# A change to a kernel

A Trainium2 kernel in raw Bass. Each change is traced through the code before it is run; then its result is given, and at the end why.

## The inputs

From the reference program:

~~~python
kernel_name = 'mk_adaln_d1_jaxref_r4_8ba7d6'
~~~

The reference program's inputs, by name, type and shape:

~~~text
L0_attn_x: float32 [1, 4096, 256]
L0_attn_Wq: float32 [256, 256]
L0_attn_Wk: float32 [256, 256]
L0_attn_Wv: float32 [256, 256]
L0_attn_Wo: float32 [256, 256]
L0_ffn_ln_scale: float32 [256]
L0_ffn_ln_bias: float32 [256]
L0_ffn_attn_w: float32 [256, 256]
L0_ffn_attn_b: float32 [256]
L0_ffn_gate_w: float32 [8, 256]
L0_ffn_w1: float32 [8, 256, 1024]
L0_ffn_b1: float32 [8, 1024]
L0_ffn_w2: float32 [8, 1024, 256]
L0_ffn_b2: float32 [8, 256]
L0_ffn_next_w: float32 [256, 256]
L0_ffn_next_b: float32 [256]
L0_c: float32 [1, 256]
L0_wmod: float32 [256, 1536]
~~~

## The kernel

This version passes the check below. Parts that the changes do not touch are left out, as marked.

~~~python
from contextlib import ExitStack
import numpy as np
import concourse.bass as bass
from concourse import mybir
from concourse.alu_op_type import AluOpType as ALU
F32 = mybir.dt.float32
BF16 = mybir.dt.bfloat16
ACT = mybir.ActivationFunctionType
AX_X = mybir.AxisListType.X
P = 128
S = 4096
D = 256
HEADS = 16
HD = D // HEADS
QUADS = 4
JH = HEADS // QUADS
CW = 512
CHUNKS = S // CW
TILES = CW // P
HALF = D // P
PARTS = 3
Q_PART = (0, 1, 2, 0, 0, 1)
K_PART = (0, 1, 0, 1, 2, 0)
Q_RUNS = ((0, 0, 3), (3, 0, 1), (4, 0, 2))
K_RUNS = ((0, 0, 2), (2, 0, 3), (5, 0, 1))
KROWS = len(Q_PART) * HD
MROWS = PARTS * JH
VW = HD + 1
# ... lines 29 to 32 left out
EPS = 1e-5
FREE = 1
def first_step(c):
    return 2 * c * (c + 1)
STEPS = [(c, kb) for c in range(CHUNKS) for kb in range(TILES * (c + 1))]
NSTEPS = len(STEPS)
SBANKS = 3
# ... lines 40 to 43 left out
def late_turns(chunks, lag):
    out, due = [], []
    for c in chunks:
        for u in max_units(c):
            out.append(u)
            for d in list(due):
                d[1] -= 1
                if d[1] == 0:
                    out.append(("turn", d[0], 0, 0, 0))
# ... lines 53 to 104 stand in the diff
SIDE_N = len(SIDE_FLAT)
assert SIDE_N % 2 == 0
assert all(s < first_step(u[1]) or u[1] < AHEAD
           for s, step in enumerate(SIDE) for us in step for u in us if u[0] == "turn")
def slot_uses(slot):
    before = len([n for n in range(HEAD_N) if n % 2 == slot])
    return before, SIDE_N // 2
def count_units(kinds, until=None):
    return len([u for u in (SIDE_FLAT if until is None else SIDE_FLAT[:until]) if u[0] in kinds])
def build(nc, x, wqk, wvT, woT, lnsb, attnT, attnb, w1, b1, w2, b2, nextT, nextb, cvec, wmod,
          rope, ident, mask, later, lastones, out):
    parts = nc.dram_tensor("parts_scratch", [PARTS, 2, HD // 2, 2 * JH, QUADS, S], BF16, kind="Internal").ap()
    with ExitStack() as whole:
        def sem(name):
            return whole.enter_context(nc.semaphore(name))
        def keep(name, shape, dt=F32):
            return whole.enter_context(nc.sbuf_tensor(name, shape, dt))
        PS = whole.enter_context(nc.psum_tensor("banks", [P, 8 * 512], F32))
        def bank(b, n=1):
            return PS[:, b * 512:(b + n) * 512]
        id_f = keep("id_f", [P, P])
        mod_bc = keep("mod_bc", [P, 6 * D])
        mod_col = keep("mod_col", [P, 16])
        wo_g = keep("wo_g", [P, HALF, D])
        att_o = keep("att_o", [P, S // P, D])
# ... lines 130 to 135 left out
def begin(engine, *semaphores):
    for s in semaphores:
        engine.sem_inc(s, FREE)
def alone(engine, passed):
    engine.sem_inc(passed, 1)
# ... lines 141 to 147 left out
def project_block(nc, sem, bank, ctx, a, v_all):
    def sb(name, shape, dt=F32):
        return ctx.enter_context(nc.sbuf_tensor(name, shape, dt))
# ... lines 151 to 162 left out
    half_neg = sb("half_neg", [P, TILES])
    xs = sb("xs", [P, 2, TILES, D])
    stats = sb("stats", [P, 2, TILES, 6])
    mv = sb("mv", [P, 2, TILES, 2])
    var_e = sb("var_e", [P, 2, TILES])
    rstd = sb("rstd", [P, 2, TILES])
    xn = sb("xn", [P, TILES, D])
# ... lines 170 to 175 left out
    passed_dve, passed_pool, passed_sp = sem("passed_dve"), sem("passed_pool"), sem("passed_sp")
# ... lines 177 to 180 left out
    x_in = [sem("x_in0"), sem("x_in1")]
    cs_in = [sem("cs_in0"), sem("cs_in1")]
    st_done, mv_done, var_done, rstd_done, xn_done = (sem("st_done"), sem("mv_done"), sem("var_done"),
                                                      sem("rstd_done"), sem("xn_done"))
# ... lines 185 to 191 left out
    T_BANKS, V_BANKS, QK_BANKS = (0, 1), (2, 3), 4
    def slots(engine, front, back, loops=CHUNKS // 2 - 1):
        front(0, 0)
        with engine.Fori(0, loops) as i:
            for off in (1, 2):
                front(i, off)
                back(i, off - 1)
        for c in range(2 * loops + 1, CHUNKS + 1):
            if c < CHUNKS:
                front(c // 2, c % 2)
            back((c - 1) // 2, (c - 1) % 2)
# ... lines 203 to 206 left out
    with nc.Block() as block:
# ... lines 208 to 210 left out
            def load_x(i, off):
                if off >= 2:
                    sp.wait_ge(xn_done, TILES * (i * 2 + off - 1))
                    alone(sp, passed_sp)
                sp.dma_start(xs[:, off % 2, :, :],
                             a["x"][0, bass.ds((i * 2 + off) * CW, CW), :].rearrange("(t p) d -> p t d", p=P))\
                    .then_inc(x_in[off % 2], 16)
# ... lines 218 to 267 left out
            def inverse_std(i, off):
                pool.wait_ge(mv_done, TILES * (i * 2 + off + 1))
                if off >= 2:
                    pool.wait_ge(xn_done, TILES * (i * 2 + off - 1))
                alone(pool, passed_pool)
                nc.gpsimd.tensor_scalar(var_e[:, off % 2, :], mv[:, off % 2, :, 1], EPS, None, ALU.add)\
                    .then_inc(var_done, 1)
                pool.wait_ge(var_done, i * 2 + off + 1)
                nc.gpsimd.tensor_tensor(rstd[:, off % 2, :], var_e[:, off % 2, :], half_neg[:, :], ALU.pow)\
                    .then_inc(rstd_done, 1)
# ... lines 278 to 302 left out
            def moments(i, off):
                par = off % 2
                dve.wait_ge(x_in[par], 16 * (i + off // 2 + 1))
                for t in range(TILES):
                    nc.vector.bn_stats(stats[:, par, t, :], xs[:, par, t, :]).then_inc(st_done, 1)
                for t in range(TILES):
                    dve.wait_ge(st_done, TILES * (i * 2 + off) + t + 1)
                    alone(dve, passed_dve)
                    nc.vector.bn_aggr(mv[:, par, t, :], stats[:, par, t, :]).then_inc(mv_done, 1)
            def normalise(i, off):
                par = off % 2
                dve.wait_ge(rstd_done, i * 2 + off + 1)
                if off:
                    dve.wait_ge(hT_ps, HALF * (i * 2 + off))
                for t in range(TILES):
                    nc.vector.tensor_scalar(xn[:, t, :], xs[:, par, t, :], mv[:, par, t, 0:1],
                                            rstd[:, par, t:t + 1], ALU.subtract, ALU.mult).then_inc(xn_done, 1)
# ... lines 320 to 368 left out
                    nc.vector.tensor_tensor(a["wo_g"][:, h, :], w_o[:, h, :], a["mod_bc"][:, 2 * D:3 * D], ALU.mult)\
# ... lines 370 to 466 left out
        def _(pe):
# ... lines 468 to 476 left out
            def turn(i, off):
                pe.wait_ge(xn_done, TILES * (i * 2 + off + 1))
                if off:
                    pe.wait_ge(hT_ev, HALF * (i * 2 + off))
                for h in range(HALF):
                    for t in range(TILES):
                        mm = nc.tensor.transpose(bank(T_BANKS[h])[:, t * P:(t + 1) * P], xn[:, t, h * P:(h + 1) * P],
                                                 a["id_f"][:, :])
                    mm.then_inc(hT_ps, 1)
            def front(i, off):
# ... lines 487 to 501 left out
                for t in range(TILES):
                    for h in range(HALF):
                        mm = nc.tensor.matmul(bank(V_BANKS[t // 2])[:, (t % 2) * D:(t % 2 + 1) * D],
                                              hT[:, off % 2, h, t * P:(t + 1) * P], w_v[:, h, :],
                                              start=(h == 0), stop=(h == HALF - 1))
                    mm.then_inc(v_ps, 1)
# ... lines 508 to 520 left out
            for n in (1, 2):
                for h in range(HALF):
                    mm = nc.tensor.matmul(bank(n - 1), c_wide[:, h, :], w_m[:, h, n * 512:(n + 1) * 512],
                                          start=(h == 0), stop=(h == HALF - 1))
            mm.then_inc(mod_ps, 1)
            pe.wait_ge(qk_ev, 2 * CHUNKS)
            mod_columns(((2, 3), (3, 4)))
# ... lines 528 to 535 stand in the diff
    o_sb = sb("o_sb", [P, 2, CW])
    mask = sb("mask_sb", [P, CW])
    id_b = sb("id_b", [P, P], BF16)
    later_k = sb("later_k", [P, P], BF16)
    mx = sb("mx", [P, QRING, TILES, JH, CHUNKS])
    nm = sb("nm", [P, QRING, TILES * JH])
    nm_r = sb("nm_r", [P, QRING, TILES * JH])
    nm_p = sb("nm_p", [P, QRING, TILES * JH, PARTS], BF16)
    l_inv = sb("l_inv", [P, 2, TILES, JH, 1])
    score = [bank(n) for n in range(SBANKS)]
    pv = bank(3)
    side = [bank(4, 2), bank(6, 2)]
    PV_ROWS = 32
# ... lines 549 to 554 stand in the diff
    exp_done = [sem(f"exp_done{b}") for b in range(SBANKS)]
    pv_done = [sem(f"pv_done{b}") for b in range(2)]
    out_ev = sem("out_ev")
    side_done = sem("side_done")
# ... lines 559 to 570 left out
        before = len([m for m in range(HEAD_N) if m % 2 == slot_of(n, False)])
# ... lines 572 to 590 left out
    with nc.Block() as block:
        @block.sync
        def _(sp):
            def load_parts(to, heads, runs, g, c, done):
                rows = a["parts"][:, :, :, heads, bass.ds(g, 1), c * CW:(c + 1) * CW]\
                    .rearrange("n e d j o s -> (n e d) (j o) s")
                for block, part, blocks in runs:
                    sp.dma_start(to[block * HD:(block + blocks) * HD], rows[part * HD:(part + blocks) * HD])\
                        .then_inc(done, 16)
# ... lines 600 to 609 left out
            sp.dma_start(k_aug[KROWS:KROWS + MROWS, :, :], a["lastones"]).then_inc(consts_in, 16)
# ... lines 611 to 614 left out
            for r in range(AHEAD, CHUNKS):
# ... lines 616 to 618 left out
            with sp.Fori(0, QUADS) as g:
                for c in range(AHEAD, CHUNKS):
                    if c > AHEAD:
                        sp.wait_ge(st_done, FREE + g * UNITS + JH * first_step(c - QRING + 1))
                    else:
# ... lines 624 to 629 stand in the diff
                    load_queries((g + 1) % QUADS, c)
                for r in range(CHUNKS):
                    last = first_step(CHUNKS - 1) + r * TILES + TILES - 1
                    sp.wait_ge(st_done, FREE + g * UNITS + JH * (last + 1))
                    alone(sp, passed_sp)
                    load_keys((g + 1) % QUADS, r)
# ... lines 636 to 641 stand in the diff
        @block.tensor
        def _(pe):
            begin(pe, st_done, *pv_done)
            def key_loads(g, r):
                pe.wait_ge(k_in[r], (g + 1) * (16 * len(K_RUNS)))
            def side_unit(g, n, head):
                kind, c, t, kc, pair = HEAD_UNITS[n] if head else SIDE_FLAT[n]
                slot = side[slot_of(n, head)]
# ... lines 650 to 660 stand in the diff
                        mm = nc.tensor.transpose(
                            slot.bitcast(BF16)[KROWS:KROWS + MROWS, t * P:(t + 1) * P],
                            nm_p[:, c % QRING, t * JH:(t + 1) * JH, :].rearrange("p j n -> p (j n)"), id_b[:, :])
                else:
                    pe.wait_ge(out_ev, FREE + g * CHUNKS + c + 1)
                    for t in range(TILES):
                        mm = nc.tensor.transpose(slot[:, t * P:(t + 1) * P], o_sb[:, c % 2, t * P:(t + 1) * P],
                                                 a["id_f"][:, :])
                mm.then_inc(side_done, 1)
# ... lines 670 to 675 stand in the diff
                q0 = max(t, 0) * P
                if kb == 0:
                    pe.wait_ge(out_ev, FREE + g * CHUNKS + c)
                u = JH * s + JH - 1
# ... lines 680 to 682 left out
                for j in range(JH):
                    mm = nc.tensor.matmul(pv[32 * j:32 * j + VW, q0:CW], v_cur[:, kb, j, :],
                                          prob[:, s % 2, j, q0:CW], start=(kb == 0),
                                          stop=(kb == TILES * (c + 1) - 1), skip_group_check=True)
                mm.then_inc(pv_done[s % 2], 1)
# ... lines 688 to 695 left out
            with pe.Fori(0, QUADS) as g:
                n = 0
                for s, (c, kb) in enumerate(STEPS):
# ... lines 699 to 704 left out
                    for j in range(JH):
                        u = JH * s + j
                        pe.wait_ge(exp_done[u % SBANKS], FREE + g * (UNITS // SBANKS) + u // SBANKS)
                        mm = nc.tensor.matmul(score[u % SBANKS][:, q0:CW],
                                              k_aug[0:KROWS + MROWS, j, kb * P:(kb + 1) * P],
                                              q_aug[0:KROWS + MROWS, c % QRING, j, q0:CW], start=True, stop=True)
                        if t >= 0:
                            mm = nc.tensor.matmul(score[u % SBANKS][:, q0:q0 + P], id_b[:, :], later_k[:, :],
# ... lines 713 to 727 stand in the diff
                    n += 1
        @block.scalar
        def _(act):
            begin(act, out_ev, *exp_done, *rows_done)
            nc.scalar.activation(id_b[:, :], a["id_f"][:, :], ACT.Copy).then_inc(id_cast, 1)
            def turn(g, n, head):
                c = (HEAD_UNITS if head else SIDE_FLAT)[n][1]
                act.wait_ge(side_done, ready_count(n, head, g))
                slot = side[slot_of(n, head)]
                act.wait_ge(rows_done[c % 2], FREE + pairs(c, g, head) * 16)
                nc.scalar.activation(m_rows[KROWS:KROWS + MROWS, c % 2, :],
                                     slot.bitcast(BF16)[KROWS:KROWS + MROWS, 0:CW], ACT.Copy)\
                    .then_inc(side_free[slot_of(n, head)], 1)
# ... lines 741 to 746 left out
            def take_out(g, c):
                last = first_step(c + 1) - 1
                act.wait_ge(pv_done[last % 2], FREE + g * (NSTEPS // 2) + last // 2 + 1)
                act.wait_ge(linv_done, FREE + g * CHUNKS + c)
                nc.scalar.activation(o_sb[:, c % 2, :], pv, ACT.Copy).then_inc(out_ev, 1)
# ... lines 752 to 756 left out
            with act.Fori(0, QUADS) as g:
                n, turned = 0, None
                for s, (c, kb) in enumerate(STEPS):
                    t = kb - TILES * c
                    q0 = max(t, 0) * P
                    for j in range(JH):
                        u = JH * s + j
                        act.wait_ge(st_done, FREE + g * UNITS + u + 1)
                        if j == 0:
                            act.wait_ge(pv_done[s % 2], FREE + g * (NSTEPS // 2) + s // 2)
                        nc.scalar.activation(prob[:, s % 2, j, q0:CW], score[u % SBANKS][:, q0:CW], ACT.Exp,
# ... lines 768 to 781 stand in the diff
                    if unit[0] == "turn":
                        turn(g, n, False)
                        turned = n
                    n += 1
                if turned is not None:
                    spread(g, turned, False)
            for par in range(2):
                act.wait_ge(rows_done[par], FREE + 16 * (QUADS * (CHUNKS // 2) + len(range(par, AHEAD, 2))))
        @block.vector
        def _(dve):
# ... lines 792 to 794 left out
            def side_unit(g, n, head):
                kind, c, t, kc, pair = HEAD_UNITS[n] if head else SIDE_FLAT[n]
                if kind == "turn":
                    return
                dve.wait_ge(side_done, ready_count(n, head, g))
                if kind == "diag":
                    alone(dve, passed_dve)
                slot = side[slot_of(n, head)]
                free = side_free[slot_of(n, head)]
                if kind == "full":
                    nc.vector.tensor_reduce(mx[:, c % QRING, t, 2 * pair:2 * pair + 2, kc],
                                            slot.rearrange("p (j s) -> p j s", j=2), AX_X, ALU.max).then_inc(free, 1)
# ... lines 807 to 835 left out
        def _(pool):
# ... lines 837 to 851 left out
            def after_unit(g, n, head):
                kind, c, t, kc, pair = (HEAD_UNITS if head else SIDE_FLAT)[n]
# ... lines 854 to 860 left out
def feed(nc, sem, bank, a):
    with ExitStack() as ctx:
        x1 = ctx.enter_context(nc.sbuf_tensor("x1", [P, S // P, D], F32))
        xaT = ctx.enter_context(nc.sbuf_tensor("xaT", [P, HALF, S], F32))
        with ExitStack() as mine:
            mix_block(nc, sem, bank, mine, a, x1, xaT)
        with ExitStack() as mine:
            expert_block(nc, sem, bank, mine, a, x1, xaT)
def mix_block(nc, sem, bank, ctx, a, x1, xaT):
    def sb(name, shape, dt=F32):
        return ctx.enter_context(nc.sbuf_tensor(name, shape, dt))
    w_a = sb("w_a", [P, HALF, D])
    ab_col = sb("ab_col", [P, HALF])
    ln_col = sb("ln_col", [P, 2 * HALF])
    half_neg = sb("half_neg2", [P, TILES])
# ... lines 876 to 1063 stand in the diff
    w1_s = sb("w1_s", [P, 2, HALF, HID])
    w2_s = sb("w2_s", [P, 2, HK, D])
    b1_s = sb("b1_s", [P, 2, HK])
    b2_s = sb("b2_s", [P, 2, HALF])
    w_n = sb("w_n", [P, HALF, D])
# ... lines 1069 to 1073 left out
    w_in, passed_sp = sem("e_w_in"), sem("e_passed_sp")
# ... lines 1075 to 1079 left out
    HB = 4
    with nc.Block() as block:
        @block.sync
        def _(sp):
            begin(sp, *y_out)
            sp.dma_start(w_n[:, :, :], a["nextT"].rearrange("(h p) n -> p h n", p=P)).then_inc(w_in, 16)
            sp.dma_start(nb_bc[:, :], a["nextb"].rearrange("(a n) -> a n", a=1).broadcast_to([P, D])).then_inc(w_in, 16)
            def load(e, par):
                sp.dma_start(w1_s[:, par, :, :],
                             a["w1"][bass.ds(e, 1), :, :].rearrange("o (h p) n -> p (o h) n", p=P)).then_inc(w1_in[par], 16)
                sp.dma_start(b1_s[:, par, :], a["b1"][bass.ds(e, 1), :, :].rearrange("o p k -> p (o k)"))\
                    .then_inc(w1_in[par], 16)
                sp.dma_start(w2_s[:, par, :, :],
                             a["w2"][bass.ds(e, 1), :, :].rearrange("o (k p) n -> p (o k) n", p=P)).then_inc(w2_in[par], 16)
# ... lines 1094 to 1199 left out
    last = np.zeros((MROWS, JH, S), mybir.dt.np(BF16))
# ... lines 1201 to 1240 left out
~~~

## The check

Each version is built for the chip and then run in the instruction-level simulator with its race detector on. The run must end, and the outputs must be finite and agree with the reference within bounds. A version can fail by a data race, a semaphore race, a deadlock, NaN or inf, wrong values, a read of memory that it has not written, or a refusal by the build. The simulator fills memory that was never written with NaN and refuses most reads of bytes that still belong to an earlier tile.

## Change 1, to the kernel above

~~~diff
--- before.py
+++ after.py
@@ -53,52 +53,70 @@
                     due.remove(d)
         due.append([c, lag])
     return out + [("turn", d[0], 0, 0, 0) for d in due]
+QRING = 4
 AHEAD = 3
 HEAD_UNITS = late_turns(range(AHEAD), 4)
+PE_COLUMN = 0.42
+PV_COLUMN = 1.79
+STEP_LEAST = 1400
+TURNED = 3
+LAG = 3
+LAG_STEPS = 2
+BACKLOG = 1500
 def side_cost(unit):
     kind, c, t, kc, pair = unit
     if kind == "full":
-        return 125 + 2 * CW * 1.04
+        return 2 * CW * PE_COLUMN, 100 + 2 * CW * 1.02
     if kind == "diag":
-        return 2 * (125 + (t + 1) * P * 1.04)
-    return 400
+        return 2 * (t + 1) * P * PE_COLUMN, 2 * (75 + (t + 1) * P * 1.04)
+    return 400, (0 if kind == "turn" else 800)
 def earliest_step(unit, next_quad):
     kind, c, t, kc, pair = unit
     if kind == "norm":
         return min(first_step(c + 1) + 3, NSTEPS)
     if next_quad:
-        return first_step(CHUNKS - 1) + TILES * (max(kc, c if kind == "turn" else kc) + 1) + 3
+        return first_step(c + QRING + 1) + 3
     return first_step(c - AHEAD) + 2
 def side_units():
-    at = [[[] for _ in range(JH)] for _ in range(NSTEPS + 1)]
+    at = [[[] for _ in range(JH + 1)] for _ in range(NSTEPS + 1)]
     width = [min(CW, CW * (c + 1) - P * kb) for c, kb in STEPS]
-    begins = [sum(width[:s]) for s in range(NSTEPS + 1)]
+    place = [[w * PE_COLUMN] * JH + [max(w * PV_COLUMN, STEP_LEAST - w * JH * PE_COLUMN)] for w in width]
+    begins = [sum(sum(t) for t in place[:s]) for s in range(NSTEPS + 1)]
     queue = [(u, False) for u in late_turns(range(AHEAD, CHUNKS), LAG)] + [(u, True) for u in HEAD_UNITS]
     norms = [("norm", c, 0, 0, 0) for c in range(CHUNKS)]
-    due, work = [], 0
+    due, pe_work, dve_work = [], 0.0, 0.0
     for unit, next_quad in queue:
-        work += side_cost(unit)
+        pe_work, dve_work = pe_work + side_cost(unit)[0], dve_work + side_cost(unit)[1]
         if unit[0] == "turn":
-            due.append((begins[NSTEPS - 1 if next_quad else first_step(unit[1]) - TURNED], work))
-    done = credit = 0.0
+            last = NSTEPS - 1 if next_quad else first_step(unit[1]) - TURNED
+            due.append((begins[last] - LAG_STEPS * 2000, pe_work, dve_work))
+    base = pe_now = dve_now = pe_done = dve_done = 0.0
+    cut = 0
     for s in range(NSTEPS):
-        for j in range(JH):
-            now = begins[s] + width[s] * j / JH
-            pace = max([(w - done) / max(d - now, 1) for d, w in due if w > done], default=0)
-            credit = min(credit + pace * width[s] / JH, 2500)
-            if norms and s >= earliest_step(norms[0], False) and j == JH - 1:
-                at[s][j].append(norms.pop(0))
-                credit -= 400
-            while queue and s >= earliest_step(*queue[0]) and (credit > side_cost(queue[0][0]) or s == NSTEPS - 1
-                                                               and j == JH - 1 and len(queue) > 2):
-                unit = queue.pop(0)[0]
-                credit -= side_cost(unit)
-                done += side_cost(unit)
+        for j in range(JH + 1):
+            base += place[s][j]
+            pe_now += place[s][j]
+            while True:
+                if norms and s >= earliest_step(norms[0], False) and j == JH:
+                    unit, pace = norms.pop(0), 1.0
+                elif queue and s >= earliest_step(*queue[0]) and not (queue[0][0][0] == "turn" and s < cut + LAG_STEPS):
+                    pace = max([(dve - dve_done) / max(t + pe - base - pe_done, 1) for t, pe, dve in due
+                                if dve > dve_done] + [0.3])
+                    flush = s == NSTEPS - 1 and j == JH - 1 and len(queue) > 2
+                    if dve_now > pe_now + BACKLOG and not flush:
+                        break
+                    unit = queue.pop(0)[0]
+                    pe_done += side_cost(unit)[0]
+                    dve_done += side_cost(unit)[1]
+                    if unit[0] == "diag":
+                        cut = s
+                else:
+                    break
+                pe_now += side_cost(unit)[0]
+                dve_now = max(dve_now, pe_now) + side_cost(unit)[1] / min(pace, 1.0)
                 at[s][j].append(unit)
     at[NSTEPS][0] += [u for u, _ in queue] + norms
     return at
-TURNED = 3
-LAG = 3
 SIDE = side_units()
 SIDE_FLAT = [u for step in SIDE for us in step for u in us]
 HEAD_N = len(HEAD_UNITS)
@@ -528,8 +546,8 @@
 def attend_block(nc, sem, bank, ctx, a, v_all):
     def sb(name, shape, dt=F32):
         return ctx.enter_context(nc.sbuf_tensor(name, shape, dt))
-    QRING = 4
     k_aug = sb("k_aug", [P, JH, S], BF16)
+    k_next = sb("k_next", [P, JH, AHEAD * CW], BF16)
     q_aug = sb("q_aug", [P, QRING, JH, CW], BF16)
     v_cur = sb("v_cur", [P, S // P, JH, VW])
     prob = sb("prob", [P, 2, JH, CW])
@@ -549,6 +567,7 @@
     passed_dve, passed_pool, passed_sp = sem("a_passed_dve"), sem("a_passed_pool"), sem("a_passed_sp")
     consts_in, id_cast, pv_zero = sem("consts_in"), sem("id_cast"), sem("pv_zero")
     k_in = [sem(f"k_in{r}") for r in range(CHUNKS)]
+    k_next_in = [sem(f"k_next_in{r}") for r in range(AHEAD)]
     v_in = [sem(f"v_in{r}") for r in range(CHUNKS)]
     q_in = [sem(f"q_in{r}") for r in range(QRING)]
     st_done = sem("scores_done")
@@ -624,6 +643,12 @@
                         sp.wait_ge(st_done, FREE + g * UNITS)
                     alone(sp, passed_sp)
                     load_queries(g, c)
+                    if c == AHEAD:
+                        sp.wait_ge(side_done, HEAD_N + g * SIDE_N)
+                        alone(sp, passed_sp)
+                        for r in range(AHEAD):
+                            load_parts(k_next[:, :, r * CW:(r + 1) * CW], slice(JH, 2 * JH), K_RUNS, (g + 1) % QUADS,
+                                       r, k_next_in[r])
                 for c in range(AHEAD):
                     sp.wait_ge(st_done, FREE + g * UNITS + JH * first_step(c + QRING + 1))
                     alone(sp, passed_sp)
@@ -636,6 +661,8 @@
                     sp.wait_ge(pv_done[last % 2], FREE + g * (NSTEPS // 2) + last // 2 + 1)
                     alone(sp, passed_sp)
                     load_values((g + 1) % QUADS, r)
+            for r in range(AHEAD):
+                sp.wait_ge(k_next_in[r], 16 * len(K_RUNS) * QUADS)
             for r in range(CHUNKS):
                 sp.wait_ge(k_in[r], 16 * len(K_RUNS) * (QUADS + 1))
                 sp.wait_ge(v_in[r], 16 * (QUADS + 1))
@@ -650,11 +677,12 @@
                 pe.wait_ge(side_free[slot_of(n, head)], FREE + uses_before(n, head, g))
                 if kind in ("full", "diag"):
                     width = CW if kind == "full" else (t + 1) * P
+                    keys = k_next if not head and c < AHEAD else k_aug
                     for jj in range(2):
                         j = 2 * pair + jj
                         mm = nc.tensor.matmul(slot[:, jj * CW:jj * CW + width],
                                               q_aug[0:KROWS, c % QRING, j, t * P:(t + 1) * P],
-                                              k_aug[0:KROWS, j, kc * CW:kc * CW + width], start=True, stop=True)
+                                              keys[0:KROWS, j, kc * CW:kc * CW + width], start=True, stop=True)
                 elif kind == "turn":
                     pe.wait_ge(cut_done, (items(c, g, head) + 1) * 4)
                     for t in range(TILES):
@@ -670,6 +698,16 @@
             def queries_loaded(g, c, head=False):
                 uses = g * (CHUNKS // QRING) + c // QRING
                 pe.wait_ge(q_in[c % QRING], (uses + 1) * (16 * len(Q_RUNS)))
+            def beside(g, n, unit):
+                if unit[0] in ("full", "diag"):
+                    nxt = 1 if unit[1] < AHEAD else 0
+                    if unit[0] == "diag" and unit[2] == 0 and unit[4] == 0 or unit[3] == 0:
+                        queries_loaded(g + nxt, unit[1])
+                    if nxt:
+                        pe.wait_ge(k_next_in[unit[3]], (g + 1) * (16 * len(K_RUNS)))
+                    else:
+                        key_loads(g, unit[3])
+                side_unit(g, n, False)
             def values(g, s):
                 c, kb = STEPS[s]
                 t = kb - TILES * c
@@ -713,15 +751,13 @@
                                                   start=False, stop=True, skip_group_check=True)
                         mm.then_inc(st_done, 1)
                         for unit in SIDE[s][j]:
-                            if unit[0] in ("full", "diag"):
-                                nxt = 1 if unit[1] < AHEAD else 0
-                                if unit[0] == "diag" and unit[2] == 0 and unit[4] == 0 or unit[3] == 0:
-                                    queries_loaded(g + nxt, unit[1])
-                                key_loads(g + nxt, unit[3])
-                            side_unit(g, n, False)
+                            beside(g, n, unit)
                             n += 1
                     if s:
                         values(g, s - 1)
+                    for unit in SIDE[s][JH]:
+                        beside(g, n, unit)
+                        n += 1
                 values(g, NSTEPS - 1)
                 for _ in SIDE[NSTEPS][0]:
                     side_unit(g, n, False)
@@ -768,14 +804,13 @@
                                              scale=float(HD) ** -0.5).then_inc(exp_done[u % SBANKS], 1)
                         if c and kb == 1 and j == 1:
                             take_out(g, c - 1)
-                        if turned is not None and j == 1:
+                        if turned is not None and j == 1 and s > turned_at:
                             spread(g, turned, False)
                             turned = None
-                    for us in SIDE[s]:
-                        for unit in us:
+                        for unit in SIDE[s][j] + (SIDE[s][JH] if j == JH - 1 else []):
                             if unit[0] == "turn":
                                 turn(g, n, False)
-                                turned = n
+                                turned, turned_at = n, s
                             n += 1
                 take_out(g, CHUNKS - 1)
                 for unit in SIDE[NSTEPS][0]:
@@ -876,188 +911,232 @@
     xs = sb("xs2", [P, 2, TILES, D])
     oc = sb("oc", [P, 2, TILES, D])
     oT = sb("oT", [P, 2, HALF, CW])
-    stats = sb("stats2", [P, 2, TILES, 6])
-    mv = sb("mv2", [P, 2, TILES, 2])
-    var_e = sb("var_e2", [P, 2, TILES])
-    rstd = sb("rstd2", [P, 2, TILES])
-    xn = sb("xn2", [P, 2, TILES, D])
+    stats = sb("stats2", [P, 2, 2, TILES, 6])
+    mv = sb("mv2", [P, 2, 2, TILES, 2])
+    var_e = sb("var_e2", [P, 2, 2, TILES])
+    rstd = sb("rstd2", [P, 2, 2, TILES])
+    xn = sb("xn2", [P, 2, 2, TILES, D])
     h2 = sb("h2", [P, 2, TILES, D])
     h2T = sb("h2T", [P, 2, HALF, CW])
-    x3T = sb("x3T", [P, 2, HALF, CW])
+    x3T = sb("x3T", [P, HALF, CW])
     passed_dve, passed_pool, passed_sp = sem("m_passed_dve"), sem("m_passed_pool"), sem("m_passed_sp")
     w_in, x_in, o_in = sem("m_w_in"), [sem("m_x_in0"), sem("m_x_in1")], [sem("m_o_in0"), sem("m_o_in1")]
     half_set = sem("m_half_set")
     oT_ps, oT_ev, wo_ps, x1_done = sem("oT_ps"), sem("oT_ev"), sem("wo_ps"), sem("x1_done")
-    st_done, mv_done, var_done, rstd_done, xn_done = (sem("m_st_done"), sem("m_mv_done"), sem("m_var_done"),
-                                                      sem("m_rstd_done"), sem("m_xn_done"))
+    st_done, mv_done, var_done, rstd_done, xn_done = (
+        [sem(f"m_{name}{k}") for k in range(2)] for name in ("st_done", "mv_done", "var_done", "rstd_done", "xn_done"))
     scaled, h2_done = sem("m_scaled"), sem("h2_done")
     h2_ps, x3_ps, h2T_ev, x3T_ev, at_ps, xa_done = (sem("h2_ps"), sem("x3_ps"), sem("h2T_ev"), sem("x3T_ev"),
                                                     sem("at_ps"), sem("xa_done"))
+    O_BANKS, H_BANKS, X3_BANKS, WO_BANKS = (0, 1), (2, 3), (4, 5), (6, 7)
+    SLOTS = CHUNKS + 2
+    def there(i, off):
+        return not isinstance(i, int) or 0 <= off < CHUNKS
+    def slots(engine, slot):
+        for s in range(2):
+            slot(0, s)
+        with engine.Fori(0, 2) as i:
+            for off in (2, 3):
+                slot(i, off)
+        for s in range(6, SLOTS):
+            slot(0, s)
     with nc.Block() as block:
         @block.sync
         def _(sp):
+            def load_o(i, off):
+                if off >= 2:
+                    sp.wait_ge(oT_ps, HALF * (i * 2 + off - 1))
+                    alone(sp, passed_sp)
+                sp.dma_start(oc[:, off % 2, :, :], a["att_o"][:, bass.ds((i * 2 + off) * TILES, TILES), :])\
+                    .then_inc(o_in[off % 2], 16)
+            def load_x(i, off):
+                if off >= 2:
+                    sp.wait_ge(x1_done, FREE + 2 * (i * 2 + off - 1))
+                    alone(sp, passed_sp)
+                sp.dma_start(xs[:, off % 2, :, :],
+                             a["x"][0, bass.ds((i * 2 + off) * CW, CW), :].rearrange("(t p) d -> p t d", p=P))\
+                    .then_inc(x_in[off % 2], 16)
+            load_o(0, 0)
+            load_x(0, 0)
+            load_o(0, 1)
+            load_x(0, 1)
             sp.dma_start(w_a[:, :, :], a["attnT"].rearrange("(h p) n -> p h n", p=P)).then_inc(w_in, 16)
             sp.dma_start(ab_col[:, :], a["attnb"]).then_inc(w_in, 16)
             sp.dma_start(ln_col[:, :], a["lnsb"]).then_inc(w_in, 16)
-            with sp.Fori(0, CHUNKS // 2) as i:
-                for par in range(2):
-                    sp.wait_ge(oT_ps, FREE + i * 4)
-                    alone(sp, passed_sp)
-                    sp.dma_start(oc[:, par, :, :], a["att_o"][:, bass.ds((i * 2 + par) * TILES, TILES), :])\
-                        .then_inc(o_in[par], 16)
-                    sp.wait_ge(x1_done, FREE + i * 4)
-                    alone(sp, passed_sp)
-                    sp.dma_start(xs[:, par, :, :],
-                                 a["x"][0, bass.ds((i * 2 + par) * CW, CW), :].rearrange("(t p) d -> p t d", p=P))\
-                        .then_inc(x_in[par], 16)
+            with sp.Fori(0, CHUNKS // 2 - 1) as i:
+                for off in (2, 3):
+                    load_o(i, off)
+                    load_x(i, off)
             for par in range(2):
                 sp.wait_ge(o_in[par], 16 * CHUNKS // 2)
                 sp.wait_ge(x_in[par], 16 * CHUNKS // 2)
         @block.tensor
         def _(pe):
-            begin(pe, oT_ps, wo_ps, at_ps, x3_ps, h2_ps)
-            pe.wait_ge(w_in, 48)
-            with pe.Fori(0, CHUNKS // 2) as i:
-                for par in range(2):
-                    pe.wait_ge(o_in[par], i * 16 + 16)
-                    pe.wait_ge(xa_done, FREE + i * 4)
-                    for h in range(HALF):
-                        for t in range(TILES):
-                            mm = nc.tensor.transpose(bank(2 * par + h)[:, t * P:(t + 1) * P],
-                                                     oc[:, par, t, h * P:(h + 1) * P], a["id_f"][:, :])
-                        mm.then_inc(oT_ps, 1)
-                for par in range(2):
-                    pe.wait_ge(oT_ev, i * 4 + par * 2 + 2)
-                    pe.wait_ge(x3T_ev, FREE + i * 4)
+            begin(pe, at_ps, x3_ps)
+            def turn(i, off, banks, at, done):
+                for h in range(HALF):
+                    for t in range(TILES):
+                        mm = nc.tensor.transpose(bank(banks[h])[:, t * P:(t + 1) * P], at[:, t, h * P:(h + 1) * P],
+                                                 a["id_f"][:, :])
+                    mm.then_inc(done, 1)
+            def turn_o(i, off):
+                pe.wait_ge(o_in[off % 2], 16 * (i + off // 2 + 1))
+                if off:
+                    pe.wait_ge(oT_ev, HALF * (i * 2 + off))
+                if off >= 3:
+                    pe.wait_ge(xa_done, FREE + HALF * (i * 2 + off - 3))
+                turn(i, off, O_BANKS, oc[:, off % 2], oT_ps)
+            def slot(i, off):
+                if there(i, off):
+                    pe.wait_ge(oT_ev, HALF * (i * 2 + off + 1))
+                    pe.wait_ge(x1_done, FREE + 2 * (i * 2 + off))
                     for t in range(TILES):
                         for h in range(HALF):
-                            mm = nc.tensor.matmul(bank(4 + 2 * par + t // 2)[:, (t % 2) * D:(t % 2 + 1) * D],
-                                                  oT[:, par, h, t * P:(t + 1) * P], a["wo_g"][:, h, :],
+                            mm = nc.tensor.matmul(bank(WO_BANKS[t // 2])[:, (t % 2) * D:(t % 2 + 1) * D],
+                                                  oT[:, off % 2, h, t * P:(t + 1) * P], a["wo_g"][:, h, :],
                                                   start=(h == 0), stop=(h == HALF - 1))
                         if t % 2:
                             mm.then_inc(wo_ps, 1)
-                for par in range(2):
-                    pe.wait_ge(h2_done, i * 2 + par + 1)
-                    for h in range(HALF):
-                        for t in range(TILES):
-                            mm = nc.tensor.transpose(bank(2 * par + h)[:, t * P:(t + 1) * P],
-                                                     h2[:, par, t, h * P:(h + 1) * P], a["id_f"][:, :])
-                        mm.then_inc(h2_ps, 1)
-                for par in range(2):
-                    pe.wait_ge(xn_done, i * (4 * TILES) + (3 + par) * TILES)
-                    for h in range(HALF):
-                        for t in range(TILES):
-                            mm = nc.tensor.transpose(bank(4 + 2 * par + h)[:, t * P:(t + 1) * P],
-                                                     xn[:, par, t, h * P:(h + 1) * P], a["id_f"][:, :])
-                        mm.then_inc(x3_ps, 1)
-                for par in range(2):
-                    pe.wait_ge(x3T_ev, FREE + i * 4 + par * 2 + 2)
-                    pe.wait_ge(h2T_ev, i * 4 + par * 2 + 2)
+                back = (i, off - 2)
+                if there(*back):
+                    pe.wait_ge(xn_done[1], FREE + TILES * (i * 2 + off - 1))
+                    pe.wait_ge(x3T_ev, FREE + HALF * (i * 2 + off - 2))
+                    turn(*back, X3_BANKS, xn[:, 1, off % 2], x3_ps)
+                if there(i, off + 1):
+                    turn_o(i, off + 1)
+                if there(i, off - 1):
+                    pe.wait_ge(h2_done, i * 2 + off)
+                    if off >= 2:
+                        pe.wait_ge(h2T_ev, HALF * (i * 2 + off - 1))
+                    turn(i, off - 1, H_BANKS, h2[:, (off - 1) % 2], h2_ps)
+                if there(*back):
+                    pe.wait_ge(x3T_ev, FREE + HALF * (i * 2 + off - 1))
+                    if there(i, off + 1):
+                        pe.wait_ge(oT_ev, HALF * (i * 2 + off + 2))
                     for m in range(HALF):
+                        if not there(i, off + 1):
+                            pe.wait_ge(xa_done, FREE + HALF * (off - 3) + m + 1)
                         for h in range(HALF):
-                            mm = nc.tensor.matmul(bank(2 * par + m), w_a[:, h, m * P:(m + 1) * P],
-                                                  x3T[:, par, h, :], start=(h == 0), stop=(h == HALF - 1))
+                            mm = nc.tensor.matmul(bank(O_BANKS[m]), w_a[:, h, m * P:(m + 1) * P],
+                                                  x3T[:, h, :], start=(h == 0), stop=(h == HALF - 1))
                         mm.then_inc(at_ps, 1)
+            turn_o(0, 0)
+            pe.wait_ge(w_in, 48)
+            slots(pe, slot)
         @block.scalar
         def _(act):
             begin(act, x3T_ev)
-            act.wait_ge(w_in, 48)
-            with act.Fori(0, CHUNKS // 2) as i:
-                for par in range(2):
-                    act.wait_ge(oT_ps, FREE + i * 4 + par * 2 + 2)
-                    act.wait_ge(wo_ps, FREE + i * 4)
+            def take_o(i, off):
+                if off >= 2:
+                    act.wait_ge(wo_ps, 2 * (i * 2 + off - 1))
+                for h in range(HALF):
+                    act.wait_ge(oT_ps, HALF * (i * 2 + off) + h + 1)
+                    nc.scalar.activation(oT[:, off % 2, h, :], bank(O_BANKS[h]), ACT.Copy).then_inc(oT_ev, 1)
+            def slot(i, off):
+                if there(i, off - 2):
+                    act.wait_ge(at_ps, FREE + HALF * (i * 2 + off - 2))
                     for h in range(HALF):
-                        nc.scalar.activation(oT[:, par, h, :], bank(2 * par + h), ACT.Copy).then_inc(oT_ev, 1)
-                for par in range(2):
-                    act.wait_ge(h2_ps, FREE + i * 4 + par * 2 + 2)
-                    act.wait_ge(xa_done, FREE + i * 4)
-                    for h in range(HALF):
-                        nc.scalar.activation(h2T[:, par, h, :], bank(2 * par + h), ACT.Copy).then_inc(h2T_ev, 1)
-                for par in range(2):
-                    act.wait_ge(x3_ps, FREE + i * 4 + par * 2 + 2)
-                    act.wait_ge(at_ps, FREE + i * 4)
-                    for h in range(HALF):
-                        nc.scalar.activation(x3T[:, par, h, :], bank(4 + 2 * par + h), ACT.Identity,
+                        act.wait_ge(x3_ps, FREE + HALF * (i * 2 + off - 2) + h + 1)
+                        nc.scalar.activation(x3T[:, h, :], bank(X3_BANKS[h]), ACT.Identity,
                                              bias=ln_col[:, HALF + h:HALF + h + 1], scale=ln_col[:, h:h + 1])\
                             .then_inc(x3T_ev, 1)
+                if there(i, off + 1):
+                    take_o(i, off + 1)
+                if there(i, off - 1):
+                    if off >= 2:
+                        act.wait_ge(xa_done, FREE + HALF * (i * 2 + off - 2))
+                    for h in range(HALF):
+                        act.wait_ge(h2_ps, HALF * (i * 2 + off - 1) + h + 1)
+                        nc.scalar.activation(h2T[:, (off - 1) % 2, h, :], bank(H_BANKS[h]), ACT.Copy)\
+                            .then_inc(h2T_ev, 1)
+            take_o(0, 0)
+            act.wait_ge(w_in, 48)
+            slots(act, slot)
         @block.vector
         def _(dve):
-            begin(dve, x1_done, xa_done)
+            begin(dve, x1_done, xa_done, xn_done[1])
             dve.wait_ge(w_in, 48)
-            with dve.Fori(0, CHUNKS // 2) as i:
-                def tile_stats(par, src, k):
-                    base = i * (4 * TILES) + k * (2 * TILES) + par * TILES
-                    for t in range(TILES):
-                        nc.vector.bn_stats(stats[:, par, t, :], src(t)).then_inc(st_done, 1)
-                    for t in range(TILES):
-                        dve.wait_ge(st_done, base + t + 1)
-                        alone(dve, passed_dve)
-                        nc.vector.bn_aggr(mv[:, par, t, :], stats[:, par, t, :]).then_inc(mv_done, 1)
-                for par in range(2):
-                    dve.wait_ge(x_in[par], i * 16 + 16)
+            def moments(k, i, off, src):
+                par = off % 2
+                for t in range(TILES):
+                    nc.vector.bn_stats(stats[:, k, par, t, :], src(t)).then_inc(st_done[k], 1)
+                for t in range(TILES):
+                    dve.wait_ge(st_done[k], TILES * (i * 2 + off) + t + 1)
+                    alone(dve, passed_dve)
+                    nc.vector.bn_aggr(mv[:, k, par, t, :], stats[:, k, par, t, :]).then_inc(mv_done[k], 1)
+            def normalise(k, i, off, src):
+                par = off % 2
+                dve.wait_ge(rstd_done[k], i * 2 + off + 1)
+                for t in range(TILES):
+                    nc.vector.tensor_scalar(xn[:, k, par, t, :], src(t), mv[:, k, par, t, 0:1],
+                                            rstd[:, k, par, t:t + 1], ALU.subtract, ALU.mult).then_inc(xn_done[k], 1)
+            def slot(i, off):
+                par, last = off % 2, (off - 1) % 2
+                if there(i, off - 1):
+                    dve.wait_ge(h2_done, i * 2 + off)
+                    moments(1, i, off - 1, lambda t: h2[:, last, t, :])
+                if there(i, off):
+                    dve.wait_ge(x_in[par], 16 * (i + off // 2 + 1))
                     for b in range(2):
-                        dve.wait_ge(wo_ps, FREE + i * 4 + par * 2 + b + 1)
+                        dve.wait_ge(wo_ps, 2 * (i * 2 + off) + b + 1)
                         nc.vector.tensor_tensor(
-                            x1[:, bass.ds((i * 2 + par) * TILES + 2 * b, 2), :],
-                            bank(4 + 2 * par + b).rearrange("p (t d) -> p t d", t=2),
+                            x1[:, bass.ds((i * 2 + off) * TILES + 2 * b, 2), :],
+                            bank(WO_BANKS[b]).rearrange("p (t d) -> p t d", t=2),
                             xs[:, par, 2 * b:2 * b + 2, :], ALU.add).then_inc(x1_done, 1)
-                    dve.wait_ge(x1_done, FREE + i * 4 + par * 2 + 2)
+                    dve.wait_ge(x1_done, FREE + 2 * (i * 2 + off) + 2)
                     alone(dve, passed_dve)
-                    tile_stats(par, lambda t, par=par: x1[:, bass.ds((i * 2 + par) * TILES + t, 1), :]
-                               .rearrange("p o d -> p (o d)"), 0)
-                for par in range(2):
-                    dve.wait_ge(rstd_done, i * 4 + par + 1)
-                    dve.wait_ge(x3_ps, FREE + i * 4)
-                    for t in range(TILES):
-                        nc.vector.tensor_scalar(
-                            xn[:, par, t, :],
-                            x1[:, bass.ds((i * 2 + par) * TILES + t, 1), :].rearrange("p o d -> p (o d)"),
-                            mv[:, par, t, 0:1], rstd[:, par, t:t + 1], ALU.subtract, ALU.mult).then_inc(xn_done, 1)
-                for par in range(2):
-                    dve.wait_ge(h2_done, i * 2 + par + 1)
-                    dve.wait_ge(xn_done, i * (4 * TILES) + (par + 1) * TILES)
-                    tile_stats(par, lambda t, par=par: h2[:, par, t, :], 1)
-                for par in range(2):
-                    dve.wait_ge(rstd_done, i * 4 + 2 + par + 1)
-                    for t in range(TILES):
-                        nc.vector.tensor_scalar(xn[:, par, t, :], h2[:, par, t, :], mv[:, par, t, 0:1],
-                                                rstd[:, par, t:t + 1], ALU.subtract, ALU.mult).then_inc(xn_done, 1)
-                for par in range(2):
-                    dve.wait_ge(h2T_ev, i * 4 + par * 2 + 2)
+                    tile = lambda t: x1[:, bass.ds((i * 2 + off) * TILES + t, 1), :].rearrange("p o d -> p (o d)")
+                    moments(0, i, off, tile)
+                if there(i, off - 1):
+                    if off >= 2:
+                        dve.wait_ge(x3_ps, FREE + HALF * (i * 2 + off - 2))
+                    normalise(1, i, off - 1, lambda t: h2[:, last, t, :])
+                if there(i, off):
+                    if off >= 2:
+                        dve.wait_ge(scaled, i * 2 + off - 1)
+                    normalise(0, i, off, tile)
+                if there(i, off - 2):
+                    dve.wait_ge(h2T_ev, HALF * (i * 2 + off - 1))
                     for m in range(HALF):
-                        dve.wait_ge(at_ps, FREE + i * 4 + par * 2 + m + 1)
+                        dve.wait_ge(at_ps, FREE + HALF * (i * 2 + off - 2) + m + 1)
                         nc.vector.scalar_tensor_tensor(
-                            out=xaT[:, m, bass.ds((i * 2 + par) * CW, CW)], in0=bank(2 * par + m),
+                            out=xaT[:, m, bass.ds((i * 2 + off - 2) * CW, CW)], in0=bank(O_BANKS[m]),
                             scalar=ab_col[:, m:m + 1], in1=h2T[:, par, m, :], op0=ALU.add, op1=ALU.add)\
                             .then_inc(xa_done, 1)
+            slots(dve, slot)
         @block.gpsimd
         def _(pool):
             nc.gpsimd.memset(half_neg[:, :], -0.5).then_inc(half_set, 1)
             pool.wait_ge(half_set, 1)
-            with pool.Fori(0, CHUNKS // 2) as i:
-                def inverse_std(par, k):
-                    n = i * 4 + 2 * k + par
-                    pool.wait_ge(mv_done, (n + 1) * TILES)
-                    alone(pool, passed_pool)
-                    nc.gpsimd.tensor_scalar(var_e[:, par, :], mv[:, par, :, 1], EPS, None, ALU.add)\
-                        .then_inc(var_done, 1)
-                    pool.wait_ge(var_done, n + 1)
-                    nc.gpsimd.tensor_tensor(rstd[:, par, :], var_e[:, par, :], half_neg[:, :], ALU.pow)\
-                        .then_inc(rstd_done, 1)
-                for par in range(2):
-                    inverse_std(par, 0)
-                for par in range(2):
-                    pool.wait_ge(xn_done, i * (4 * TILES) + (par + 1) * TILES)
-                    pool.wait_ge(h2_ps, FREE + i * 4)
+            def inverse_std(k, i, off):
+                par = off % 2
+                pool.wait_ge(mv_done[k], TILES * (i * 2 + off + 1))
+                if off >= 2 or (k == 1 and off >= 1):
+                    pool.wait_ge(xn_done[k], (FREE if k else 0) + TILES * (i * 2 + off - 1))
+                alone(pool, passed_pool)
+                nc.gpsimd.tensor_scalar(var_e[:, k, par, :], mv[:, k, par, :, 1], EPS, None, ALU.add)\
+                    .then_inc(var_done[k], 1)
+                pool.wait_ge(var_done[k], i * 2 + off + 1)
+                nc.gpsimd.tensor_tensor(rstd[:, k, par, :], var_e[:, k, par, :], half_neg[:, :], ALU.pow)\
+                    .then_inc(rstd_done[k], 1)
+            def slot(i, off):
+                par = off % 2
+                if there(i, off - 1):
+                    inverse_std(1, i, off - 1)
+                if there(i, off):
+                    inverse_std(0, i, off)
+                    pool.wait_ge(xn_done[0], TILES * (i * 2 + off + 1))
+                    if off >= 2:
+                        pool.wait_ge(h2_ps, HALF * (i * 2 + off - 1))
+                        pool.wait_ge(xn_done[1], FREE + TILES * (i * 2 + off - 1))
                     nc.gpsimd.tensor_tensor(
-                        h2[:, par, :, :], xn[:, par, :, :],
+                        h2[:, par, :, :], xn[:, 0, par, :, :],
                         a["mod_bc"][:, 4 * D:5 * D].unsqueeze(1).broadcast_to([P, TILES, D]), ALU.mult).then_inc(scaled, 1)
-                    pool.wait_ge(scaled, i * 2 + par + 1)
+                    pool.wait_ge(scaled, i * 2 + off + 1)
                     nc.gpsimd.tensor_tensor(
                         h2[:, par, :, :], h2[:, par, :, :],
                         a["mod_bc"][:, 3 * D:4 * D].unsqueeze(1).broadcast_to([P, TILES, D]), ALU.add).then_inc(h2_done, 1)
-                for par in range(2):
-                    inverse_std(par, 1)
+            slots(pool, slot)
 def expert_block(nc, sem, bank, ctx, a, x1, xaT):
     def sb(name, shape, dt=F32):
         return ctx.enter_context(nc.sbuf_tensor(name, shape, dt))
~~~

### Trace

1. The hunks in order.
- Scheduler: `QRING` becomes global. `side_units` uses a PE/DVE cost model with `JH + 1` places per step. The next quad's start becomes `first_step(c + QRING + 1) + 3`.
- `attend_block`: new `k_next` [P, 4, 1536] BF16 and `k_next_in[0..2]`.
- SP: loads `k_next` once per quad at `c == AHEAD`, and waits for it at the end.
- PE: `keys = k_next if not head and c < AHEAD else k_aug`; a new `beside`; side units also after `values`.
- ACT: turns are taken inside the j loop; `spread` is gated by `s > turned_at`.
- `mix_block`: rewritten as a 10-slot pipeline. Statistics semaphores split per k, `x3T` single, banks O(0,1), H(2,3), X3(4,5), WO(6,7).

2. Space. `k_next` takes 4*1536*2 = 12288 bytes per partition. The printed attend buffers (32768 + 16384 + 8704 + 16384 + 4096 and small ones) plus the kept 32768 + 6144 + 2048 leave tens of KiB under the roughly 208 KiB that the Trainium skill gives. `v_all` is not printed, so the total cannot be formed exactly. In mix, `xn` doubles to 16 KiB and `x3T` halves; that is small.

3. Who writes `k_next` before its first read? `load_parts(k_next[:, :, r * CW:(r + 1) * CW], ...)` issues len(K_RUNS) = 3 DMAs into rows 0..95, 48 counts on `k_next_in[r]`. The reader takes `keys[0:KROWS, ...]` with kc <= c < 3, after `pe.wait_ge(k_next_in[unit[3]], (g + 1) * 48)`. At g=0 that is 48, at g=3 it is 192. Head units keep `k_aug`. The full multiple of 16 per DMA is waited for, as the skill demands.

4. Can the reload at quad g overwrite keys still being read? SP waits `side_done >= HEAD_N + g * SIDE_N`, every side unit of the quads before. Those include norm 7, which PE issues after `values(g, NSTEPS - 1)` and which needs `take_out(g, CHUNKS - 1)` on ACT. Neither needs an SP load from the new quad, so SP is released. Queries for chunk 3 are loaded before the wait, and chunk 4 queries come later. No cycle.

5. Next-quad queries. Chunk 0 of quad g+1 uses `q_aug` slot 0, held by chunk 4. SP loads it after `JH * first_step(5)` = 4*60 scores; units start at step 63 at the earliest and wait in `queries_loaded(g + 1, 0)`. Chunks 1 and 2: loads after 84 and 112, units from 87 and 115 at the earliest. The rows written by a spread follow these units, hence follow the last score of chunk c+4. In the SP stream the thresholds run 60, 84, 112, then 116 for key 0: rising.

6. Does the removed `key_loads(g + nxt, ...)` for c < 3 leave main scores of quad g+1 on an unwaited `k_aug`? The old side units waited for `k_in[0..2]` at (g+2)*48 before the quad changed; now they wait on `k_next_in`. The main matmul reads `k_aug[0:KROWS + MROWS, j, kb * P:...]` at step 0, and side units of chunk 3 call `key_loads(g, 0)` only from step 2. Any own wait of the main loop would stand in lines 699 to 704, which are left out. The printed lines neither show nor exclude it; this stays the open risk.

7. ACT order against PE. PE's order is SIDE[s][0..3], `values(s-1)`, SIDE[s][4]; ACT takes SIDE[s][j], with place 4 after j=3, so n agrees. A turn at place 4 needs PE to finish `values(s-1)`. At kb == 1 that needs `out_ev` from `take_out`, which ACT ran at j == 1. A turn at j=0 in that step precedes `values`, so it does not need it. No circular wait.

8. Can a turn overwrite a pending `turned`? A turn at step s is spread at s+1, j=1. In the queue the closest turns are chunk 7 and next chunk 0: with 3 units lag, then 5 remaining units of chunk 0 and 4 more, about 9 units lie between, if `max_units(0)` holds 4*2 diags. Near one unit per 1.1 µs of DVE cost, that is several steps, and a turn also waits two steps after a cut. `turned_at` is set with `turned` and tested only when that is not None. The exact schedule needs the unseen `max_units`; the printed assert guards its deadlines.

9. Mix trip shape. Slots 0, 1 are static, `Fori(0, 2)` covers 2..5, statics cover 6..9. `there` is true for a register, where chunks n-2..n+1 span 0..6. SP's three trips load chunks 2..7. `o_in[1]` for chunk 3 is waited as 16*(0+1+1) = 32, `o_in[0]` for chunk 4 as 16*(0+2+1) = 48: right.

10. O banks, shared by `turn_o` and the `at` matmul. In slot n=4: `turn_o(5)` waits `oT_ev >= 10` and `xa_done >= 1+2*2 = 5`, so chunks 0 and 1 are read out; chunk 1's `at` was slot 3's. Then `at(2)` waits `oT_ev >= 12`, chunk 5 copied out. In slot 7, with no turn, it waits `xa_done >= 1+8+m+1`, chunk 4's bank m. Slots 8 and 9 follow alike. DVE may read bank 1 while PE writes bank 0, which are different banks, so the skill's collision rule is kept.

11. Other banks. X3 at slot n: `x3T_ev >= 1+2(n-2)`, prior chunk evacuated. H: `h2T_ev >= 2(n-1)`. WO: `x1_done >= 1+2n`, where slot 0 asks for 1, given by `begin(dve, x1_done, ...)`. All hold.

12. SBUF reuse. Single `x3T`: ACT waits `at_ps >= 1+2(n-2)`, chunks through n-3 consumed. `oT`: `wo_ps >= 2(m-1)`. `h2T`: `xa_done >= 1+2(n-2)`. `h2`: Pool waits for both `h2_ps` and `xn_done[1]` of chunk n-2. `xn[0]`: `scaled >= n-1`; `xn[1]`: `x3_ps >= 1+2(n-2)`, chunk n-3. `rstd` waits on `xn_done[k]`, with FREE only for k=1, the one begun. Each names the previous user of its parity.

13. Cycle test in slot n. DVE moments(n-1) needs Pool's h2 of slot n-1; DVE x1(n) needs PE wo(n), first in PE's slot. Pool's two inverses need moments only; DVE normalises next, and Pool's scale follows. PE `at(n-2)` needs ACT x3T(n-2) and oT(n+1), which need PE turns earlier in the slot. DVE xa(n-2) comes last. Every wait points to earlier work.

14. Operands. Pool touches only SBUF; `scalar_tensor_tensor` has one PSUM input; transposes stay fp32. Same-engine reads after writes carry waits: `st_done[k]`, `x1_done`, `var_done[k]`, `scaled`.

15. Weighing. No printed line yields a fault. The riskiest new access is the side read of `k_next`, closed by `k_next_in[unit[3]]` and by SP's `side_done` wait. The remaining doubt is a possible race on `k_aug` at a quad's first steps (step 6), behind unseen lines. The forecast is a pass.

Verdict before the run: it passes the check (chance of passing: 70 in 100).

### Result

The version passed the check.

## Why change 1 passed

A near version deadlocked:

~~~text
DeadlockException: Deadlock detected!
simulate(): machine quiescent with 13 timeline(s) still parked — deadlock:
  Core 0: PE waits for ACT, ACT waits for PE.
  The program has branches, so an instruction said to be still to come may never run.
  Core 0: PE is stuck at I-3540 (Matmult, kernel.py:672): side_free1 (Sem177) is 90 and must be >= 91. ACT I-6369 (Activation, kernel.py:760) adds 1 on each pass of its loop, and ACT is stuck in that loop at I-7076; 151 more instructions would add to it.
[cut]
~~~

From that version to this one (the hunks that bear on the fault; 8 others are left out):

~~~diff
--- before.py
+++ after.py
@@ -791,12 +805,11 @@
                         if c and kb == 1 and j == 1:
                             take_out(g, c - 1)
-                        if turned is not None and j == 1:
+                        if turned is not None and j == 1 and s > turned_at:
                             spread(g, turned, False)
                             turned = None
-                    for us in SIDE[s]:
-                        for unit in us:
+                        for unit in SIDE[s][j] + (SIDE[s][JH] if j == JH - 1 else []):
                             if unit[0] == "turn":
                                 turn(g, n, False)
-                                turned = n
+                                turned, turned_at = n, s
                             n += 1
                 take_out(g, CHUNKS - 1)
~~~

The weakest place is ACT's position for a turn. PE issues `SIDE[s][j]` right after score j, and each side unit first waits on `side_free` for its slot. A turn's slot is freed only by ACT's Copy in `turn`.

In the near version ACT ran turns after all four exps of the step. If PE meets a turn at j = 0, 1 or 2 and then another unit on that slot before score 3, PE waits for ACT's turn. ACT meanwhile waits at `act.wait_ge(st_done, FREE + g * UNITS + u + 1)` for a score behind that PE unit.

The message fits: PE's Matmult needs `side_free1` at 91 while it is 90, the adder is an ACT Activation, and "PE waits for ACT, ACT waits for PE". That I-7076 sits on such a score wait is likely; its semaphore is not named.

Now `for unit in SIDE[s][j] + (SIDE[s][JH] if j == JH - 1 else [])` runs the turn after exp j, which needs only scores and `values` matmuls that PE issued before it. The test `s > turned_at` keeps `spread` to a later step.

The rule comes from the code: each in-order stream must issue a release before any wait that needs it. The earlier passing kernel also ran turns last; likely its credit-paced placement avoided the pattern, since no printed line forbids it.

The trace in hindsight. Step 7 decided it: "ACT takes SIDE[s][j]" with no circular wait. It tested `values` and `out_ev`, and did not spell out the reuse of the turn's slot before the step's last score, which is what the near run met.

Step 8 is false in "with 3 units lag, then 5 remaining units of chunk 0 and 4 more, about 9 units". Chunk 7 is the last of its `late_turns` call, so its turn follows its last unit directly. With 8 units in chunk 0, as the step assumes, 8 + 4 = 12 units lie between the turns.

Step 13 is false in "Pool's two inverses need moments only": `inverse_std` also waits on `xn_done[k]`, as step 12 says. That wait is for the chunk two before, normalised in an earlier slot, so the step's conclusion stands.

Steps 2, 6 and 8 rested on left-out lines: `v_all`, the main loop's key wait and `max_units`. The pass settles space and the `k_aug` doubt for the simulator; a chip was not run.

To carry over. When a change spreads side work between the scores of one step, check that the engine releasing a PSUM slot does so at the matching place in its own stream, before it waits for a score that the slot's next user precedes.
